# Vision transformer layer: retention, routed experts, shared class token row

A Trainium2 kernel in raw Bass, and a series of changes to it. Each change is traced through the code, then its result is given.

Phase 1 walks 16 images of two 512-token blocks, does the projection, normalisation, retention and routing, and writes `n_dram`, `r_dram` and `c_dram`; the class token takes one extra row, `CLS` = 32. Phase 2 loads each block back and runs eight experts on it, with float32r high and low parts standing in for float32. There the tensor engine's `first` fills `pair[0]` and `pair[1]`, the scalar engine applies `gelu`, the vector engine takes the low part, and `biases` and `second` fill `pair[2]` and `pair[3]` in turn for the vector engine to add into `acc` and then `total`. Counting semaphores order all of it: `y_added` starts at `HEAD` = 1 and gains `USES` = 9 per block, one from `start_sum` and eight from `add_y`, and `y_mm` gains nine per block from `biases` and `second`.

## The inputs

The reference program's inputs, by name, type and shape:

~~~text
x: float32 [16, 512, 512, 1]
cls_tok: float32 [1, 1, 256]
L0_tok_pos_emb: float32 [4096, 64]
L0_tok_dense_w: float32 [256, 256]
L0_tok_dense_b: float32 [256]
L0_attn_W_Q: float32 [256, 256]
L0_attn_W_K: float32 [256, 256]
L0_attn_W_V: float32 [256, 256]
L0_ffn_router_w: float32 [8, 256]
L0_ffn_w1: float32 [8, 256, 256]
L0_ffn_b1: float32 [8, 256]
L0_ffn_w2: float32 [8, 256, 256]
L0_ffn_b2: float32 [8, 256]
~~~

## The kernel

This version passes the check below. Parts that the changes do not touch are left out, as marked.

~~~python
from contextlib import ExitStack
import numpy as np
import concourse.bass as bass
from concourse import mybir
F32 = mybir.dt.float32
F32R = mybir.dt.float32r
U32 = mybir.dt.uint32
ALU = mybir.AluOpType
ACT = mybir.ActivationFunctionType
AX = mybir.AxisListType
P = 128
IMG, PATCH = 512, 16
B = 16
D = 256
KC = D // P
S = (IMG // PATCH) ** 2
TILES = 4
W = TILES * P
NJ = S // W
NB = B * NJ
E = 8
GAMMA = 0.96875
DECAY = GAMMA ** P
EPS = 1e-5
CLS = NB
def vit_kernel(nc, x_fm, pos_fm, dense_w, dense_b, cls_rows, wq, wk, wv, router_fm, w1, b1_fm, w2, b2,
               rope, mask, ident, iota, lo_rows, out):
    n_dram = nc.dram_tensor("n_fm", [NB + 1, P, KC, W], F32, kind="Internal").ap()
    r_dram = nc.dram_tensor("residual", [NB + 1, P, TILES, D], F32, kind="Internal").ap()
    c_dram = nc.dram_tensor("combine_fm", [NB + 1, 3 * E, W], F32, kind="Internal").ap()
    top = ExitStack()
    with top:
        def sem(name):
            return top.enter_context(nc.semaphore(name))
        def wait(eng, s, value):
            if not isinstance(value, int) or value > 0:
                eng.wait_ge(s, value)
        pair = [top.enter_context(nc.psum_tensor(f"pair{n}", [P, 2, 512], F32)) for n in range(4)]
        combine = top.enter_context(nc.sbuf_tensor("combine", [P, NB + 1, TILES, E], F32))
        n_stored = [sem(f"n_stored{j}") for j in range(NJ)]
        r_stored = [sem(f"r_stored{j}") for j in range(NJ)]
        c_stored = [sem(f"c_stored{j}") for j in range(NJ)]
        cls_stored = sem("cls_stored")
        phase1(nc, top, sem, wait, pair, combine, n_stored, r_stored, c_stored, cls_stored, n_dram, r_dram,
               c_dram, x_fm, pos_fm, dense_w, dense_b, cls_rows, wq, wk, wv, router_fm, rope, mask, ident, iota)
        phase2(nc, top, sem, wait, pair, combine, n_dram, r_dram, c_dram, w1, b1_fm, w2, b2, lo_rows, out)
def phase1(nc, top, sem, wait, pair, combine, n_stored, r_stored, c_stored, cls_stored, n_dram, r_dram, c_dram,
           x_fm, pos_fm, dense_w, dense_b, cls_rows, wq, wk, wv, router_fm, rope, mask, ident, iota):
    ctx = ExitStack()
    with ctx:
        def sb(name, shape, dt=F32):
            return ctx.enter_context(nc.sbuf_tensor(name, shape, dt))
# ... lines 53 to 83 left out
        z_sb = sb("z_sb", [P, NJ * TILES, KC, D])
        nt_sb = sb("nt_sb", [P, NJ, KC, W])
        r_sb = sb("r_sb", [P, NJ, TILES, D])
        ct_sb = sb("ct_sb", [3 * E, NJ, W])
        lg = sb("lg", [P, TILES, E])
        top8 = sb("top8", [P, TILES, 8])
# ... lines 90 to 107 left out
        s0 = sb("s0", [P, 1])
        loaded = sem("loaded")
        x_loaded = [sem(f"x_loaded{j}") for j in range(NJ)]
        half_set = sem("half_set")
# ... lines 112 to 119 left out
        at_mm, a_hi_done, a_lo_done = sem("at_mm"), sem("a_hi_done"), sem("a_lo_done")
        q_mm, k_mm, v_mm = sem("q_mm"), sem("k_mm"), sem("v_mm")
        rope_mult, rope_done = sem("rope_mult"), sem("rope_done")
        v_done = sem("v_done")
        s_mm, p_done = sem("s_mm"), sem("p_done")
        kt_mm, kt_done = sem("kt_mm"), sem("kt_done")
        dz_mm, z_done = sem("dz_mm"), sem("z_done")
        o_mm, h1_done = sem("o_mm"), sem("h1_done")
        r_done = sem("r_done")
        nt_mm, nt_done = sem("nt_mm"), sem("nt_done")
        lg_mm, lg_done = sem("lg_mm"), sem("lg_done")
        top_done, idx_done = sem("top_done"), sem("idx_done")
        below_done, expo_done = sem("below_done"), sem("expo_done")
        route = sem("route")
        ct_mm, ct_done = sem("ct_mm"), sem("ct_done")
        cls_mm, cls_qkv, cls_state = sem("cls_mm"), sem("cls_qkv"), sem("cls_state")
        cls_score, shares_done, split_hi = sem("cls_score"), sem("shares_done"), sem("split_hi")
        apart = sem("apart")
        LOADS = 13 * 16
        ROUTE = 13
        CLS_STORES = 16 * 3 * TILES
        def parity(j, d):
            return (j + d) % NJ
        def image(i, j, d):
            return i + (j + d) // NJ
        def lives(i, j, d):
            return not isinstance(i, int) or 0 <= NJ * i + j + d < NB
        def own(i, j, d=0):
            return NJ * i + j + d + 1
        def both(i, j, d=0):
            return own(i, j, d) + 1
        def states_through(i, j, d=0):
            last = NJ * TILES - 1
            return last * image(i, j, d) + (last if parity(j, d) == NJ - 1 else TILES * (parity(j, d) + 1))
        def state_tiles(j):
            return range(TILES - 1 if j == NJ - 1 else TILES)
        def wait_apart(eng, s, count):
            eng.wait_ge(s, count)
            eng.sem_inc(apart, 1)
        def schedule(eng, turn):
            for j in range(NJ):
                turn(0, j)
            with eng.Fori(1, B - 1) as i:
                for j in range(NJ):
                    turn(i, j)
            for i in (B - 1, B):
                for j in range(NJ):
                    turn(i, j)
        block = ctx.enter_context(nc.Block())
        @block.sync
        def _(sp):
            for dst, src in ((ident_sb[:, :], ident), (mask_sb[:, :], mask), (iota_sb[:, :], iota),
                             (h0[:, 0, 0, :], cls_rows), (router_sb[:, :, :], router_fm),
                             (dense_sb[:, :, :], dense_w.rearrange("(k p) n -> p k n", p=P)),
                             (bias_sb[:, :], dense_b), (pos_sb[:, :, :], pos_fm),
                             (qkv_sb[:, 0, :, :], wq.rearrange("(k p) n -> p k n", p=P)),
                             (qkv_sb[:, 1, :, :], wk.rearrange("(k p) n -> p k n", p=P)),
                             (qkv_sb[:, 2, :, :], wv.rearrange("(k p) n -> p k n", p=P)),
                             (rope_sb[:, 0:2, :, :], rope[:, 0:2]), (rope_sb[:, 2:4, :, :], rope[:, 2:4])):
                sp.dma_start(dst, src).then_inc(loaded, 16)
            def load_x(i, j):
                wait(sp, h0_mm, 2 * own(i, j, -2))
                sp.dma_start(x_sb[:, j, :, :], x_fm[bass.ds(NJ * i + j, 1)].rearrange("a p k t -> (a p) k t"))\
                    .then_inc(x_loaded[j], 16)
            def store_n(i, j):
                wait(sp, nt_done, 2 * both(i, j))
                sp.dma_start(n_dram[bass.ds(NJ * i + j, 1)].rearrange("a p k t -> (a p) k t"), nt_sb[:, j, :, :])\
                    .then_inc(n_stored[j], 16)
            def store_r(i, j):
                wait(sp, r_done, both(i, j))
                sp.dma_start(r_dram[bass.ds(NJ * i + j, 1)].rearrange("a p c n -> (a p) c n"), r_sb[:, j, :, :])\
                    .then_inc(r_stored[j], 16)
            def store_c(i, j):
                wait(sp, ct_done, both(i, j))
                sp.dma_start(c_dram[bass.ds(NJ * i + j, 1)].rearrange("a p t -> (a p) t"), ct_sb[:, j, :])\
                    .then_inc(c_stored[j], 16)
            load_x(0, 0)
            load_x(0, 1)
            sp.wait_ge(nt_done, 2)
            sp.wait_ge(r_done, 1)
            sp.wait_ge(ct_done, 1)
            for c in range(TILES):
                tile = slice(c * P, (c + 1) * P)
                sp.dma_start(n_dram[CLS, :, :, tile], nt_sb[:, 1, :, 0:P]).then_inc(cls_stored, 16)
                sp.dma_start(r_dram[CLS, :, c, :], r_sb[:, 1, 0, :]).then_inc(cls_stored, 16)
                sp.dma_start(c_dram[CLS, :, tile], ct_sb[:, 1, 0:P]).then_inc(cls_stored, 16)
            def turn(i, j):
                if lives(i, j, 2):
                    load_x(image(i, j, 2), j)
                if lives(i, j, -1):
                    store_r(image(i, j, -1), parity(j, -1))
                    store_n(image(i, j, -1), parity(j, -1))
                if lives(i, j, -2):
                    store_c(image(i, j, -2), j)
            schedule(sp, turn)
            sp.wait_ge(cls_stored, CLS_STORES)
            for j in range(NJ):
                for stored in (n_stored, r_stored, c_stored):
                    sp.wait_ge(stored[j], 16 * B)
        @block.tensor
        def _(pe):
            def split_product(dst, x, w, x_stationary):
                passes = [(k, a, b) for k in range(KC) for a, b in ((0, 1), (1, 0), (0, 0))]
                for n, (k, a, b) in enumerate(passes):
                    lhs, rhs = (x[a](k), w[b](k)) if x_stationary else (w[b](k), x[a](k))
                    mm = pe.matmul(dst, lhs, rhs, start=(n == 0), stop=(n == len(passes) - 1))
                return mm
            def half_bank(buf, c, width=D):
                return buf[:, c // 2, (c % 2) * D:(c % 2) * D + width]
            def transpose_tiles(src, dst, ready, base, tiles, done):
                for k in range(KC):
                    for c in range(tiles):
                        if k == 0:
                            pe.wait_ge(ready, base + c + 1)
                        mm = pe.transpose(dst[:, k, c * P:(c + 1) * P], src[:, c, k * P:(k + 1) * P], ident_sb[:, :])
                    mm.then_inc(done, 1)
            def project(i, j):
                pe.wait_ge(x_loaded[j], 16 * (i + 1))
                wait(pe, rope_mult, 2 * own(i, j, -1) - 1)
                for c in range(TILES):
                    for k in range(KC):
                        mm = pe.matmul(half_bank(pair[0], c), x_sb[:, j, k, c * P:(c + 1) * P], dense_sb[:, k, :],
                                       start=(k == 0), stop=(k == KC - 1))
                    if c % 2:
                        mm.then_inc(h0_mm, 1)
            def transpose_a(i, j):
                wait(pe, h1_done, 2 * both(i, j, -2))
                transpose_tiles(a_sb, pair[3], normed[0], TILES * own(i, j, -1) + 1, TILES, at_mm)
            def qkv(i, j):
# ... lines 249 to 253 left out
                for m, (dst, done) in enumerate(((pair[0], q_mm), (pair[1], k_mm))):
                    if m == 1:
                        wait(pe, z_done, states_through(i, j, -2) + 2 if lives(i, j, -1) else 0)
                    for f in range(KC):
                        w = [lambda k, half=half: half[:, m, k, f * P:(f + 1) * P] for half in (qkv_hi, qkv_lo)]
# ... lines 259 to 289 left out
            def retention(i, j):
# ... lines 291 to 293 left out
                for c in range(TILES):
                    if c > 0 or j > 0:
                        pe.wait_ge(z_done, states_through(i, j, -1) + c)
                    for k in range(KC):
# ... lines 298 to 302 left out
            def transpose_n(i, j):
                if lives(i, j, 2):
                    pe.wait_ge(h0_done, 2 * own(i, j, 2))
                else:
                    pe.wait_ge(rope_mult, 2 * NB)
                    pe.wait_ge(nt_done, 2 * both(i, j, -1))
                transpose_tiles(n_sb, pair[0], normed[1], TILES * own(i, j, -1) + 1, TILES, nt_mm)
            def logits(src, tiles):
                for c in range(tiles):
                    for k in range(KC):
                        mm = pe.matmul(pair[3][:, 0, c * E:(c + 1) * E], src[:, k, c * P:(c + 1) * P],
                                       router_sb[:, k, :], start=(k == 0), stop=(k == KC - 1))
                mm.then_inc(lg_mm, 1)
            def transpose_shares(tiles):
                for c in range(tiles):
                    mm = pe.transpose(pair[3][0:3 * E, 1, c * P:(c + 1) * P],
                                      c3[:, c, :, :].rearrange("p a e -> p (a e)").bitcast(F32), ident_sb[:, :])
                mm.then_inc(ct_mm, 1)
            pe.wait_ge(loaded, LOADS)
            for c in range(S // P):
                for k in range(KC):
# ... lines 324 to 343 left out
            pe.wait_ge(cls_state, 1)
            logits(nt_sb[:, 1, :, :], 1)
            project(0, 0)
            pe.wait_ge(route, ROUTE)
# ... lines 348 to 350 left out
            transpose_a(0, 0)
            def turn(i, j):
                if lives(i, j, 0):
                    qkv(i, j)
                if lives(i, j, -1):
                    retention(image(i, j, -1), parity(j, -1))
                if lives(i, j, 1):
                    project(image(i, j, 1), parity(j, 1))
                if lives(i, j, 0):
                    scores(i, j)
                if lives(i, j, 1):
                    transpose_a(image(i, j, 1), parity(j, 1))
                if lives(i, j, -1):
                    transpose_n(image(i, j, -1), parity(j, -1))
                if lives(i, j, 0):
                    state_steps(i, j)
                if lives(i, j, 1) and lives(i, j, -1):
                    pe.wait_ge(a_hi_done, 2 * both(i, j, 1))
                    pe.wait_ge(a_lo_done, 2 * both(i, j, 1))
                if lives(i, j, -1):
                    pe.wait_ge(nt_done, 2 * both(i, j, -1))
                    logits(nt_sb[:, parity(j, -1), :, :], TILES)
                if lives(i, j, -2):
                    pe.wait_ge(route, ROUTE * both(i, j, -2))
                    pe.wait_ge(ct_done, both(i, j, -3))
                    transpose_shares(TILES)
            schedule(pe, turn)
        @block.scalar
        def _(act):
            def copy_banks(dst, src, need, count, done):
                for m in range(2):
                    act.wait_ge(need, count + m + 1)
                    act.activation(dst(m), src[:, m, :], ACT.Copy).then_inc(done, 1)
            def split_a(i, j):
                wait(act, v_mm, 2 * own(i, j, -1))
                copy_banks(lambda m: a_hi[:, m, :], pair[3], at_mm, 2 * both(i, j, -1), a_hi_done)
            def copy_v(i, j):
                wait(act, o_mm, 2 * own(i, j, -2))
                copy_banks(lambda m: v_sb[:, j, 2 * m:2 * m + 2, :].rearrange("p c n -> p (c n)"), pair[2], v_mm,
                           2 * own(i, j, -1), v_done)
            def copy_kt(i, j):
                wait(act, dz_mm, states_through(i, j, -1))
                copy_banks(lambda m: kt_sb[:, 2 * m:2 * m + 2, :].rearrange("p c n -> p (c n)"), pair[2], kt_mm,
                           2 * own(i, j, -1), kt_done)
            def cls_is_stored(i, j):
                if j == 1 and isinstance(i, int):
                    act.wait_ge(cls_stored, CLS_STORES)
            def copy_n(i, j):
                wait(act, n_stored[j], 16 * i)
                cls_is_stored(i, j)
                wait(act, lg_mm, both(i, j, -2))
                copy_banks(lambda m: nt_sb[:, j, m, :], pair[0], nt_mm, 2 * both(i, j, -1), nt_done)
            def exps(tiles, turn_no):
                act.wait_ge(below_done, turn_no + 1)
                act.activation(expo[:, 0:tiles, :], below[:, 0:tiles, :], ACT.Exp).then_inc(expo_done, 1)
            def copy_shares(i, j):
                wait(act, c_stored[j], 16 * i)
                cls_is_stored(i, j)
                act.wait_ge(ct_mm, both(i, j))
                act.activation(ct_sb[:, j, :], pair[3][0:3 * E, 1, :], ACT.Copy).then_inc(ct_done, 1)
            for m in range(2):
                act.wait_ge(at_mm, m + 1)
# ... lines 413 to 420 left out
            for m in range(2):
                act.wait_ge(nt_mm, m + 1)
                act.activation(nt_sb[:, 1, m, 0:P], pair[0][:, m, 0:P], ACT.Copy).then_inc(nt_done, 1)
            exps(1, 0)
            act.wait_ge(ct_mm, 1)
            act.activation(ct_sb[:, 1, 0:P], pair[3][0:3 * E, 1, 0:P], ACT.Copy).then_inc(ct_done, 1)
            split_a(0, 0)
            def turn(i, j):
                if lives(i, j, 0):
                    copy_v(i, j)
                if lives(i, j, -2):
                    exps(TILES, both(i, j, -3))
                if lives(i, j, 0):
                    copy_kt(i, j)
                if lives(i, j, 1):
                    split_a(image(i, j, 1), parity(j, 1))
                if lives(i, j, -1):
                    copy_n(image(i, j, -1), parity(j, -1))
                if lives(i, j, -2):
                    copy_shares(image(i, j, -2), j)
            schedule(act, turn)
        @block.vector
        def _(dve):
# ... lines 444 to 457 left out
            def two_tiles(buf, m):
                return buf[:, 2 * m:2 * m + 2, :].rearrange("p c n -> p (c n)")
            def add_position(i, j):
                wait(dve, h1_done, 2 * both(i, j, -2))
                for m in range(2):
                    dve.wait_ge(h0_mm, 2 * own(i, j, -1) + m + 1)
                    dve.tensor_tensor(two_tiles(h0[:, j, :, :], m), pair[0][:, m, :],
                                      two_tiles(posw, 2 * j + m), ALU.add).then_inc(h0_done, 1)
                dve.wait_ge(h0_done, 2 * own(i, j))
                norm(0, h0[:, j, :, :], a_sb, TILES, both(i, j, -1), lambda: dve.wait_ge(at_mm, 2 * both(i, j, -1)))
            def low_a(i, j):
                wait(dve, v_mm, 2 * own(i, j, -1))
                for m in range(2):
                    dve.wait_ge(a_hi_done, 2 * both(i, j, -1) + m + 1)
                    dve.tensor_tensor(a_lo[:, m, :], pair[3][:, m, :], a_hi[:, m, :].bitcast(F32), ALU.subtract)\
                        .then_inc(a_lo_done, 1)
            def rotate(i, j, m):
                src, mm = ((pair[0], q_mm), (pair[1], k_mm))[m]
                wait(dve, rope_done, 2 * own(i, j, -1) + m)
                dve.wait_ge(mm, 2 * own(i, j))
                for dst, table in ((by_cos, 2 * m), (by_sin, 2 * m + 1)):
                    ins = dve.tensor_tensor(dst[:, :, :], src[:, :, :],
                                            rope_sb[:, table, j:j + 1, :].to_broadcast([P, 2, W]), ALU.mult)
                ins.then_inc(rope_mult, 1)
            def masked(i, j):
                dve.wait_ge(s_mm, own(i, j))
                wait(dve, o_mm, 2 * own(i, j, -1))
                dve.tensor_tensor(p_sb[:, :, :], pair[1][:, 0, :].rearrange("p (c n) -> p c n", c=TILES),
                                  mask_sb[:, :].unsqueeze(1).to_broadcast([P, TILES, P]), ALU.mult)\
                    .then_inc(p_done, 1)
# ... lines 488 to 496 left out
            def after_retention(i, j):
                dve.wait_ge(r_done, both(i, j, -1))
                for m in range(2):
                    dve.wait_ge(o_mm, 2 * own(i, j, -1) + m + 1)
                    dve.tensor_tensor(two_tiles(h1, m), pair[3][:, m, :], two_tiles(h0[:, j, :, :], m), ALU.add)\
                        .then_inc(h1_done, 1)
                dve.wait_ge(h1_done, 2 * both(i, j))
                norm(1, h1, n_sb, TILES, both(i, j, -1), lambda: dve.wait_ge(nt_mm, 2 * both(i, j, -1)))
            def take_logits(tiles, turn_no):
                dve.wait_ge(lg_mm, turn_no + 1)
                dve.tensor_copy(lg[:, 0:tiles, :], pair[3][:, 0, 0:tiles * E].rearrange("p (c e) -> p c e", e=E))\
                    .then_inc(lg_done, 1)
            def router(tiles, turn_no, kept):
                T = slice(0, tiles)
                shape = [P, tiles, E]
                taken = [ROUTE * turn_no]
                def step(ins):
                    ins.then_inc(route, 1)
                    taken[0] = taken[0] + 1
                def steps_landed():
                    dve.wait_ge(route, taken[0])
# ... lines 518 to 559 left out
            dve.memset(half[:, :], -0.5).then_inc(half_set, 1)
            dve.wait_ge(loaded, LOADS)
            norm(0, h0[:, 0, :, :], a_sb, 1, 0, lambda: None)
            dve.wait_ge(posw_mm, 1)
# ... lines 564 to 580 left out
            take_logits(1, 0)
            router(1, 0, combine[:, CLS, 0:1, :])
            dve.wait_ge(posw_done, 1)
            add_position(0, 0)
            low_a(0, 0)
            def turn(i, j):
                if lives(i, j, -2):
                    take_logits(TILES, both(i, j, -3))
                if lives(i, j, 0):
                    rotate(i, j, 0)
                    rotate(i, j, 1)
                if lives(i, j, -2):
                    router(TILES, both(i, j, -3),
                           combine[:, bass.ds(NJ * i + j - 2, 1), :, :].rearrange("p a c e -> p (a c) e"))
                if lives(i, j, -1):
                    after_retention(image(i, j, -1), parity(j, -1))
                if lives(i, j, 1):
                    add_position(image(i, j, 1), parity(j, 1))
                if lives(i, j, 0):
                    masked(i, j)
                if lives(i, j, 1):
                    low_a(image(i, j, 1), parity(j, 1))
                if lives(i, j, 0):
                    states(i, j)
            schedule(dve, turn)
        @block.gpsimd
        def _(pool):
            def inverse_deviation(which, tiles, turn_no):
                wait_apart(pool, moments_done[which], turn_no + 1)
                pool.tensor_scalar(var_eps[which][:, 0:tiles], moments[which][:, 0:tiles, 1], EPS, None, ALU.add)\
                    .then_inc(var_done[which], 1)
                pool.wait_ge(var_done[which], turn_no + 1)
                pool.tensor_tensor(rstd[which][:, 0:tiles], var_eps[which][:, 0:tiles], half[:, 0:tiles], ALU.pow)\
                    .then_inc(rstd_done[which], 1)
            def rotate(i, j, m):
                if m == 0:
                    wait(pool, o_mm, 2 * own(i, j, -2))
                    dst = q_sb[:, j, :, :]
                else:
                    wait(pool, kt_mm, 2 * own(i, j, -1))
                    dst = k_sb[:, :, :]
                pool.wait_ge(rope_mult, 2 * own(i, j, -1) + m + 1)
                pool.tensor_tensor(dst[:, 0, :], by_cos[:, 0, :], by_sin[:, 1, :], ALU.subtract)
                pool.tensor_tensor(dst[:, 1, :], by_cos[:, 1, :], by_sin[:, 0, :], ALU.add).then_inc(rope_done, 1)
            def residual(i, j):
                wait(pool, r_stored[j], 16 * i)
                if j == 1 and isinstance(i, int):
                    pool.wait_ge(cls_stored, CLS_STORES)
                pool.wait_ge(normed[1], TILES * own(i, j) + 1)
                pool.tensor_tensor(r_sb[:, j, :, :], h1[:, :, :], n_sb[:, :, :], ALU.add).then_inc(r_done, 1)
            pool.wait_ge(half_set, 1)
            inverse_deviation(0, 1, 0)
            pool.wait_ge(loaded, LOADS)
            whole = "p m k n -> p (m k n)"
            pool.tensor_scalar(qkv_hi[:, :, :, :].rearrange(whole), qkv_sb[:, :, :, :].rearrange(whole), 1.0, 0.0,
                               ALU.mult, ALU.add).then_inc(split_hi, 1)
            pool.wait_ge(split_hi, 1)
            pool.tensor_tensor(qkv_lo[:, :, :, :].rearrange(whole), qkv_sb[:, :, :, :].rearrange(whole),
                               qkv_hi[:, :, :, :].rearrange(whole).bitcast(F32), ALU.subtract).then_inc(qkv_split, 1)
            inverse_deviation(1, 1, 0)
            pool.wait_ge(normed[1], 1)
            pool.tensor_tensor(r_sb[:, 1, 0, :], h1[:, 0, :], n_sb[:, 0, :], ALU.add).then_inc(r_done, 1)
            inverse_deviation(0, TILES, 1)
            def turn(i, j):
                if lives(i, j, 0):
                    rotate(i, j, 0)
                    rotate(i, j, 1)
                if lives(i, j, -1):
                    inverse_deviation(1, TILES, both(i, j, -2))
                if lives(i, j, 1):
                    inverse_deviation(0, TILES, both(i, j, 0))
                if lives(i, j, -1):
                    residual(image(i, j, -1), parity(j, -1))
            schedule(pool, turn)
def phase2(nc, top, sem, wait, pair, combine, n_dram, r_dram, c_dram, w1, b1_fm, w2, b2_rows, lo_rows, out):
    ctx = ExitStack()
    with ctx:
        def sb(name, shape, dt=F32):
            return ctx.enter_context(nc.sbuf_tensor(name, shape, dt))
# ... lines 660 to 673 left out
        c_in = sb("c_in", [3 * E, NJ, W], F32R)
        g = sb("g", [P, 2, KC, W])
        g_hi = sb("g_hi", [P, 2, KC, W], F32R)
        g_lo = sb("g_lo", [P, 2, KC, W], F32R)
        share = sb("share", [P, TILES, E])
        acc = sb("acc", [P, TILES, D])
        total = sb("total", [P, TILES, D])
        weights_in, small_in = sem("weights_in"), sem("small_in")
        w_hi_done, w_split = sem("w_hi_done"), sem("w_split")
        b2_steps = sem("b2_steps")
        block_in = [sem(f"block_in{j}") for j in range(NJ)]
        n_hi_done, n_lo_done = sem("n_hi_done"), sem("n_lo_done")
        h_mm, gelu_done, g_hi_done, g_lo_done = sem("h_mm"), sem("gelu_done"), sem("g_hi_done"), sem("g_lo_done")
        y_mm, share_done, y_added = sem("y_mm"), sem("share_done"), sem("y_added")
        out_stored = sem("out_stored")
        LOADS = 3 * 16
        USES = E + 1
        HEAD = 1
        def schedule(eng, turn):
            with eng.Fori(0, B) as i:
                for j in range(NJ):
                    turn(i, j)
            turn(B, 0)
        def blocks(i, j):
            return NJ * i + j
        def is_cls(i):
            return isinstance(i, int)
        block = ctx.enter_context(nc.Block())
        @block.sync
        def _(sp):
            def load(i, j):
                at = bass.ds(NJ * i + j, 1)
                sp.dma_start(n_in[:, j, :, :], n_dram[at].rearrange("a p k t -> (a p) k t")).then_inc(block_in[j], 16)
                sp.dma_start(c_in[:, j, :].bitcast(F32), c_dram[at].rearrange("a p t -> (a p) t"))\
                    .then_inc(block_in[j], 16)
                sp.dma_start(r_in[:, j, :, :], r_dram[at].rearrange("a p c n -> (a p) c n")).then_inc(block_in[j], 16)
            load(0, 0)
            for m in range(3):
                sp.dma_start(b2_sb[m * E:(m + 1) * E, :], b2_rows).then_inc(small_in, 16)
            sp.dma_start(rows_sb[:, :], lo_rows).then_inc(small_in, 16)
            sp.dma_start(b1_sb[:, :, :], b1_fm).then_inc(small_in, 16)
            for e in range(E):
                for m, w in enumerate((w1, w2)):
                    sp.dma_start(raw[:, e, m, :, :], w[e].rearrange("(k p) n -> p k n", p=P)).then_inc(weights_in, 16)
            with sp.Fori(0, B) as i:
                for j in range(NJ):
                    sp.wait_ge(y_added, HEAD + USES * blocks(i, j))
                    load(i + (j + 1) // NJ, (j + 1) % NJ)
                    sp.wait_ge(y_added, HEAD + USES * (blocks(i, j) + 1))
                    sp.dma_start(out[bass.ds(i, 1), 1 + j * W:1 + (j + 1) * W, :]
                                 .rearrange("a (c p) n -> p (a c) n", p=P), total[:, :, :]).then_inc(out_stored, 16)
            sp.wait_ge(y_added, HEAD + USES * (NB + 1))
            sp.dma_start(out[:, 0, :], total[0:B, 0, :]).then_inc(out_stored, 16)
            sp.wait_ge(out_stored, 16 * (NB + 1))
        @block.tensor
        def _(pe):
            def first(i, j, e, width=W):
                s = E * blocks(i, j) + e
                if e == 0:
                    pe.wait_ge(n_hi_done, blocks(i, j) + 1)
                    pe.wait_ge(n_lo_done, blocks(i, j) + 1)
                pe.wait_ge(w_split, 2 * e + 1)
                wait(pe, gelu_done, 2 * (s - 1))
                for f in range(KC):
                    n = 0
                    for k in range(KC):
                        for wt, x in ((w_lo, n_hi), (w_hi, n_lo), (w_hi, n_hi)):
                            mm = pe.matmul(pair[e % 2][:, f, 0:width], wt[:, e, 0, k, f * P:(f + 1) * P],
                                           x[:, j, k, 0:width], start=(n == 0), stop=(n == 3 * KC - 1))
                            n += 1
                    mm.then_inc(h_mm, 1)
            def half_bank(j, use, c):
                return pair[2 + (j + use) % 2][:, c // 2, (c % 2) * D:(c % 2) * D + D]
            def biases(i, j, tiles):
                pe.wait_ge(block_in[j], LOADS * (i + 1))
                pe.wait_ge(b2_steps, 4)
                pe.wait_ge(y_added, HEAD + USES * blocks(i, j) - 1)
                for c in range(tiles):
                    mm = pe.matmul(half_bank(j, 0, c), c_in[:, j, c * P:(c + 1) * P], b2_3[:, :],
                                   start=True, stop=True)
                mm.then_inc(y_mm, 1)
            def second(i, j, e, tiles):
                s = E * blocks(i, j) + e
                pe.wait_ge(g_lo_done, s + 1)
                pe.wait_ge(w_split, 2 * e + 2)
                pe.wait_ge(y_added, HEAD + USES * blocks(i, j) + e)
                for c in range(tiles):
                    n = 0
                    for k in range(KC):
                        for x, wt in ((g_hi, w_lo), (g_lo, w_hi), (g_hi, w_hi)):
                            mm = pe.matmul(half_bank(j, e + 1, c), x[:, e % 2, k, c * P:(c + 1) * P],
                                           wt[:, e, 1, k, :], start=(n == 0), stop=(n == 3 * KC - 1))
                            n += 1
                mm.then_inc(y_mm, 1)
            first(0, 0, 0)
            def turn(i, j):
                width, tiles = (P, 1) if is_cls(i) else (W, TILES)
                for e in range(E):
                    if e + 1 < E:
                        first(i, j, e + 1, width)
                    elif not is_cls(i):
                        first(i + (j + 1) // NJ, (j + 1) % NJ, 0)
                    if e == 0:
                        biases(i, j, tiles)
                    second(i, j, e, tiles)
            schedule(pe, turn)
        @block.scalar
        def _(act):
            def high_n(i, j):
                act.wait_ge(block_in[j], LOADS * (i + 1))
                act.activation(n_hi[:, j, :, :], n_in[:, j, :, :], ACT.Copy).then_inc(n_hi_done, 1)
            def gelu(i, j, e, width=W):
                s = E * blocks(i, j) + e
                wait(act, g_lo_done, s - 1)
                for f in range(KC):
                    act.wait_ge(h_mm, 2 * s + f + 1)
                    act.activation(g[:, e % 2, f, 0:width], pair[e % 2][:, f, 0:width], ACT.Gelu,
                                   bias=b1_sb[:, e, f:f + 1]).then_inc(gelu_done, 1)
                if e >= 2:
                    act.wait_ge(y_mm, USES * blocks(i, j) + e)
                else:
                    wait(act, y_mm, USES * blocks(i, j) - 1 + e if not isinstance(i, int) or i > 0 else 0)
                act.wait_ge(gelu_done, 2 * s + 2)
                act.activation(g_hi[:, e % 2, :, 0:width], g[:, e % 2, :, 0:width], ACT.Copy).then_inc(g_hi_done, 1)
            act.wait_ge(small_in, 16 * 5)
            high_n(0, 0)
            gelu(0, 0, 0)
            def turn(i, j):
                for e in range(1, E):
                    gelu(i, j, e, P if is_cls(i) else W)
                    if e == 4 and not is_cls(i):
                        high_n(i + (j + 1) // NJ, (j + 1) % NJ)
                if not is_cls(i):
                    gelu(i + (j + 1) // NJ, (j + 1) % NJ, 0)
            schedule(act, turn)
        @block.vector
        def _(dve):
            def low_n(i, j):
                dve.wait_ge(n_hi_done, blocks(i, j) + 1)
                dve.tensor_tensor(n_lo[:, j, :, :], n_in[:, j, :, :], n_hi[:, j, :, :].bitcast(F32), ALU.subtract)\
                    .then_inc(n_lo_done, 1)
            def low_g(i, j, e, width=W):
                s = E * blocks(i, j) + e
                dve.wait_ge(g_hi_done, s + 1)
                dve.tensor_tensor(g_lo[:, e % 2, :, 0:width], g[:, e % 2, :, 0:width],
                                  g_hi[:, e % 2, :, 0:width].bitcast(F32), ALU.subtract).then_inc(g_lo_done, 1)
            def whole_bank(buf, m):
                return buf[:, 2 * m:2 * m + 2, :].rearrange("p c n -> p (c n)")
            def start_sum(i, j, tiles):
                at = CLS if is_cls(i) else NJ * i + j
                dve.wait_ge(y_mm, USES * blocks(i, j) + 1)
                dve.wait_ge(y_added, HEAD + USES * blocks(i, j))
                if tiles == 1:
                    dve.tensor_tensor(acc[:, 0, :], pair[2 + j % 2][:, 0, 0:D], r_in[:, j, 0, :], ALU.add)\
                        .then_inc(y_added, 1)
                else:
                    ins = dve.tensor_tensor(acc[:, :, :].rearrange("p (m c) n -> p m (c n)", m=2),
                                            pair[2 + j % 2][:, :, :],
                                            r_in[:, j, :, :].rearrange("p (m c) n -> p m (c n)", m=2), ALU.add)
                    ins.then_inc(y_added, 1)
                dve.tensor_copy(share[:, 0:tiles, :],
                                combine[:, bass.ds(at, 1), 0:tiles, :].rearrange("p a c e -> p (a c) e"))\
                    .then_inc(share_done, 1)
                dve.wait_ge(share_done, blocks(i, j) + 1)
            def add_y(i, j, e, tiles):
                dve.wait_ge(y_mm, USES * blocks(i, j) + e + 2)
                dve.wait_ge(y_added, HEAD + USES * blocks(i, j) + e + 1)
                dst = acc
                if e == E - 1:
                    wait(dve, out_stored, 16 * blocks(i, j))
                    dst = total
                for c in range(tiles):
                    ins = dve.scalar_tensor_tensor(
                        dst[:, c, :], pair[2 + (j + e + 1) % 2][:, c // 2, (c % 2) * D:(c % 2) * D + D],
                        share[:, c, e:e + 1], acc[:, c, :], ALU.mult, ALU.add)
                ins.then_inc(y_added, 1)
            dve.nop().then_inc(y_added, HEAD)
            dve.wait_ge(small_in, 16 * 5)
            dve.tensor_copy(b2_hi[:, :], b2_sb[:, :]).then_inc(b2_steps, 1)
            dve.wait_ge(b2_steps, 1)
            dve.tensor_tensor(b2_low[:, :], b2_sb[:, :], b2_hi[:, :].bitcast(F32), ALU.subtract).then_inc(b2_steps, 1)
            dve.tensor_scalar(b2_top[:, :], b2_hi[:, :].bitcast(F32), rows_sb[:, 0:1], None, ALU.mult)\
                .then_inc(b2_steps, 1)
            dve.wait_ge(b2_steps, 3)
            dve.scalar_tensor_tensor(b2_3[:, :], b2_low[:, :], rows_sb[:, 1:2], b2_top[:, :], ALU.mult, ALU.add)\
                .then_inc(b2_steps, 1)
            low_n(0, 0)
            low_g(0, 0, 0)
            def turn(i, j):
                width, tiles = (P, 1) if is_cls(i) else (W, TILES)
                for e in range(E):
                    if e + 1 < E:
                        low_g(i, j, e + 1, width)
                    elif not is_cls(i):
                        low_g(i + (j + 1) // NJ, (j + 1) % NJ, 0)
                    if e == 0:
                        start_sum(i, j, tiles)
                    add_y(i, j, e, tiles)
                    if e == 4 and not is_cls(i):
                        low_n(i + (j + 1) // NJ, (j + 1) % NJ)
            schedule(dve, turn)
        @block.gpsimd
        def _(pool):
            for e in range(E):
                for m in range(2):
                    n = 2 * e + m
                    pool.wait_ge(weights_in, 16 * 2 * E)
                    src = raw[:, e, m, :, :]
                    pool.tensor_scalar(w_hi[:, e, m, :, :], src, 1.0, 0.0, ALU.mult, ALU.add).then_inc(w_hi_done, 1)
                    pool.wait_ge(w_hi_done, n + 1)
                    pool.tensor_tensor(w_lo[:, e, m, :, :], src, w_hi[:, e, m, :, :].bitcast(F32), ALU.subtract)\
                        .then_inc(w_split, 1)
_INS = ("x_fm", "pos_fm", "dense_w", "dense_b", "cls_rows", "wq", "wk", "wv", "router_fm", "w1", "b1_fm", "w2",
        "b2", "rope", "mask", "ident", "iota", "lo_rows")
def _patches(img):
    n, g = img.shape[0], IMG // PATCH
    return img.reshape(n, g, PATCH, g, PATCH).transpose(0, 2, 4, 1, 3).reshape(n, D, S)
def _tables():
    inv_freq = (np.float32(1.0) / np.float32(10000.0) ** (np.arange(0, D, 2, dtype=np.float32) / np.float32(D)))
    angle = (inv_freq[:, None] * np.arange(1, S + 1, dtype=np.float32)[None, :]).astype(np.float64)
    at = np.arange(S) % P
    grow, fall = GAMMA ** (at + 1.0), GAMMA ** (P - 1.0 - at)
    rope = np.stack([np.cos(angle) * grow, np.sin(angle) * grow, np.cos(angle) * fall, np.sin(angle) * fall], axis=1)
    j, i = np.arange(P)[:, None], np.arange(P)[None, :]
    mask = np.where(j <= i, GAMMA ** -float(P), 0.0)
    lo = np.repeat([0.0, 1.0, 0.0], E)
    return {
        "rope": rope.reshape(P, 4, NJ, W).astype(np.float32),
        "mask": mask.astype(np.float32),
# ... lines 903 to 906 left out
def kernel(**inputs):
    import numpy as _np
    import concourse.bacc as _bacc
    from concourse import mybir as _mybir
    from concourse.bass_utils import run_bass_kernel_spmd as _run
    a = {k: _np.asarray(v) for k, v in inputs.items()}
    halves = _np.concatenate([_np.arange(0, D, 2), _np.arange(1, D, 2)])
    x = _patches(a["x"].reshape(B, IMG, IMG)).reshape(B, KC, P, NJ, W).transpose(0, 3, 2, 1, 4).reshape(NB, P, KC, W)
    g = IMG // 8
    pos = a["L0_tok_pos_emb"].reshape(g, g, 8, 8).transpose(0, 2, 1, 3).reshape(1, IMG, IMG)
# ... lines 917 to 934 left out
    for name in _INS:
        v = _np.ascontiguousarray(given[name])
        arrays[name] = v
        args[name] = nc.dram_tensor(name, v.shape, _mybir.dt.from_np(v.dtype), kind="ExternalInput").ap()
    out = nc.dram_tensor("out", (B, S + 1, D), _mybir.dt.float32, kind="ExternalOutput").ap()
    vit_kernel(nc, out=out, **args)
    r = _run(nc, [arrays], core_ids=[0])
    return r.results[0]["out"]
~~~

## The check

Each version is built for the chip and then run in the instruction-level simulator with its race detector on. The run must end, and the outputs must be finite and agree with the reference within bounds. A version can fail by a data race (a PSUM bank conflict among them), a semaphore race, a deadlock, NaN or inf, wrong values, a read of memory that it has not written, or a refusal by the build. The simulator fills memory that was never written with NaN and refuses most reads of bytes that still belong to an earlier tile.

## Change 1, to the kernel above

~~~diff
--- before.py
+++ after.py
@@ -688,16 +688,17 @@
         out_stored = sem("out_stored")
         LOADS = 3 * 16
         USES = E + 1
-        HEAD = 1
         def schedule(eng, turn):
-            with eng.Fori(0, B) as i:
+            for j in range(NJ):
+                turn(0, j)
+            with eng.Fori(1, B) as i:
                 for j in range(NJ):
                     turn(i, j)
             turn(B, 0)
         def blocks(i, j):
             return NJ * i + j
         def is_cls(i):
-            return isinstance(i, int)
+            return isinstance(i, int) and i == B
         block = ctx.enter_context(nc.Block())
         @block.sync
         def _(sp):
@@ -715,14 +716,16 @@
             for e in range(E):
                 for m, w in enumerate((w1, w2)):
                     sp.dma_start(raw[:, e, m, :, :], w[e].rearrange("(k p) n -> p k n", p=P)).then_inc(weights_in, 16)
-            with sp.Fori(0, B) as i:
-                for j in range(NJ):
-                    sp.wait_ge(y_added, HEAD + USES * blocks(i, j))
-                    load(i + (j + 1) // NJ, (j + 1) % NJ)
-                    sp.wait_ge(y_added, HEAD + USES * (blocks(i, j) + 1))
-                    sp.dma_start(out[bass.ds(i, 1), 1 + j * W:1 + (j + 1) * W, :]
-                                 .rearrange("a (c p) n -> p (a c) n", p=P), total[:, :, :]).then_inc(out_stored, 16)
-            sp.wait_ge(y_added, HEAD + USES * (NB + 1))
+            def turn(i, j):
+                if is_cls(i):
+                    return
+                wait(sp, y_added, USES * blocks(i, j))
+                load(i + (j + 1) // NJ, (j + 1) % NJ)
+                sp.wait_ge(y_added, USES * (blocks(i, j) + 1))
+                sp.dma_start(out[bass.ds(i, 1), 1 + j * W:1 + (j + 1) * W, :]
+                             .rearrange("a (c p) n -> p (a c) n", p=P), total[:, :, :]).then_inc(out_stored, 16)
+            schedule(sp, turn)
+            sp.wait_ge(y_added, USES * (NB + 1))
             sp.dma_start(out[:, 0, :], total[0:B, 0, :]).then_inc(out_stored, 16)
             sp.wait_ge(out_stored, 16 * (NB + 1))
         @block.tensor
@@ -747,7 +750,7 @@
             def biases(i, j, tiles):
                 pe.wait_ge(block_in[j], LOADS * (i + 1))
                 pe.wait_ge(b2_steps, 4)
-                pe.wait_ge(y_added, HEAD + USES * blocks(i, j) - 1)
+                wait(pe, y_added, USES * blocks(i, j) - 1)
                 for c in range(tiles):
                     mm = pe.matmul(half_bank(j, 0, c), c_in[:, j, c * P:(c + 1) * P], b2_3[:, :],
                                    start=True, stop=True)
@@ -756,7 +759,7 @@
                 s = E * blocks(i, j) + e
                 pe.wait_ge(g_lo_done, s + 1)
                 pe.wait_ge(w_split, 2 * e + 2)
-                pe.wait_ge(y_added, HEAD + USES * blocks(i, j) + e)
+                wait(pe, y_added, USES * blocks(i, j) + e)
                 for c in range(tiles):
                     n = 0
                     for k in range(KC):
@@ -822,7 +825,7 @@
             def start_sum(i, j, tiles):
                 at = CLS if is_cls(i) else NJ * i + j
                 dve.wait_ge(y_mm, USES * blocks(i, j) + 1)
-                dve.wait_ge(y_added, HEAD + USES * blocks(i, j))
+                wait(dve, y_added, USES * blocks(i, j))
                 if tiles == 1:
                     dve.tensor_tensor(acc[:, 0, :], pair[2 + j % 2][:, 0, 0:D], r_in[:, j, 0, :], ALU.add)\
                         .then_inc(y_added, 1)
@@ -837,7 +840,7 @@
                 dve.wait_ge(share_done, blocks(i, j) + 1)
             def add_y(i, j, e, tiles):
                 dve.wait_ge(y_mm, USES * blocks(i, j) + e + 2)
-                dve.wait_ge(y_added, HEAD + USES * blocks(i, j) + e + 1)
+                dve.wait_ge(y_added, USES * blocks(i, j) + e + 1)
                 dst = acc
                 if e == E - 1:
                     wait(dve, out_stored, 16 * blocks(i, j))
@@ -847,7 +850,6 @@
                         dst[:, c, :], pair[2 + (j + e + 1) % 2][:, c // 2, (c % 2) * D:(c % 2) * D + D],
                         share[:, c, e:e + 1], acc[:, c, :], ALU.mult, ALU.add)
                 ins.then_inc(y_added, 1)
-            dve.nop().then_inc(y_added, HEAD)
             dve.wait_ge(small_in, 16 * 5)
             dve.tensor_copy(b2_hi[:, :], b2_sb[:, :]).then_inc(b2_steps, 1)
             dve.wait_ge(b2_steps, 1)
~~~

The change peels the first image out of the second phase's loop, drops `HEAD` and its opening increment from every `y_added` count, and narrows `is_cls` to `i == B`. Two things are to be checked: whether every `y_added` threshold, skipped ones included, still names the addition it guards, and whether `gelu` in the peeled turns rewrites `g_hi` only after the matmuls reading it have finished.

Each block adds nine to `y_added`. With b = `blocks(i, j)`, the count is 9b + 1 after `start_sum` and 9b + e + 2 after `add_y` of expert e. `add_y` waits for 9b + e + 1, the sum before it. `start_sum` and the load wait for 9b, the previous block's e = 7, and the `out` store waits for 9(b + 1). `second` waits for 9b + e, the reader of the buffer two uses back. `biases` waits for 9b - 1, the previous block's e = 6, last reader of `pair[2 + j % 2]`. Only block 0 skips, at 0 or -1, where phase 2 has no earlier user. `is_cls(0)` is false, so image 0 keeps four tiles.

At `i` = 0, `gelu` skips `y_mm` for e < 2. In block 0 these are the first writes of both `g_hi` halves. In block 1, e = 0 waits for `h_mm` 17 and 18 from `first(0, 1, 0)`, queued behind `second(0, 0, 6)`; e = 1 waits for 19 and 20, queued behind `second(0, 0, 7)`. Matmuls complete in program order by the Trainium skill's tensor engine page, so both readers have finished.

Verdict: it passes the check.

Result: the version passed the check.

## Change 2, on top of change 1

This one passes the check and is taken as given; a later change starts from it.

~~~diff
--- before.py
+++ after.py
@@ -795,7 +795,7 @@
                 if e >= 2:
                     act.wait_ge(y_mm, USES * blocks(i, j) + e)
                 else:
-                    wait(act, y_mm, USES * blocks(i, j) - 1 + e if not isinstance(i, int) or i > 0 else 0)
+                    wait(act, y_mm, USES * blocks(i, j) - 1 + e)
                 act.wait_ge(gelu_done, 2 * s + 2)
                 act.activation(g_hi[:, e % 2, :, 0:width], g[:, e % 2, :, 0:width], ACT.Copy).then_inc(g_hi_done, 1)
             act.wait_ge(small_in, 16 * 5)
~~~

## Change 3, on top of change 2

~~~diff
--- before.py
+++ after.py
@@ -698,7 +698,7 @@
         def blocks(i, j):
             return NJ * i + j
         def is_cls(i):
-            return isinstance(i, int) and i == B
+            return isinstance(i, int)
         block = ctx.enter_context(nc.Block())
         @block.sync
         def _(sp):
~~~

The change makes `is_cls` true for every Python integer `i`, while `schedule` still peels the turns of image 0 with integer indices. Two things are to be checked: whether the turns of image 0 process their full width and tiles with their own `combine` rows, and whether sync still issues the loads and `out` stores that later `block_in` and `out_stored` waits count on.

`schedule` calls `turn(0, 0)` and `turn(0, 1)` with the integer 0, so `is_cls(0)` is now true in both. Each takes `width, tiles = (P, 1)`, and `start_sum` reads `combine` row `CLS` instead of rows 0 and 1. On the scalar engine `if e == 4 and not is_cls(i)` drops `high_n(0, 1)`, so `n_hi[:, 1]` is not written. The tensor engine still enters `turn(0, 1)` and issues `first(0, 1, 1, P)`. With e = 1 that call passes over the `n_hi_done` wait, and its `gelu_done` threshold, 2 * (9 - 1) = 16, is met by block 0's eight `gelu` calls. Its first matmul reads `n_hi[:, 1, 0, 0:128]`, bytes last held by phase 1's buffers. The simulator refuses that read; a chip would multiply leftovers.

Sync's `turn` returns at once for image 0, so `load(0, 1)`, `load(1, 0)` and two `out` stores disappear. `biases(0, 1)` would then wait for `block_in[1]` at 48, while the first load into that slot stands behind `y_added` at 18. That deadlock comes second, because `first` precedes `biases` in the turn.

Verdict: it reads memory that it has not written, or goes out of bounds.

Result: the version read memory that it had not written, or went out of bounds.

~~~text
RuntimeError: Attempt to read data for sbuf tensor n_hi (id: 78) accessed memory that's potentially conflicting with
  - v_sb (line 52, 
~~~

## Change 4, to the kernel above

~~~diff
--- before.py
+++ after.py
@@ -837,7 +837,7 @@
                 dve.wait_ge(share_done, blocks(i, j) + 1)
             def add_y(i, j, e, tiles):
                 dve.wait_ge(y_mm, USES * blocks(i, j) + e + 2)
-                dve.wait_ge(y_added, HEAD + USES * blocks(i, j) + e + 1)
+                dve.wait_ge(y_added, USES * blocks(i, j) + e + 1)
                 dst = acc
                 if e == E - 1:
                     wait(dve, out_stored, 16 * blocks(i, j))
~~~

The change drops `HEAD` from the `y_added` wait in `add_y`, lowering its threshold by one, while the opening `nop` still adds `HEAD`. Two things are to be checked: whether the write of `acc` by the preceding `add_y` has landed before the next `add_y` reads it, and whether the write of `acc` by `start_sum` has landed before `add_y` with `e == 0` reads it.

The `nop` leaves `y_added` at 1, `start_sum` of block 0 makes it 2, and `add_y` with e = 0 makes it 3 after its last tile. `add_y` with e = 1 now waits for 0 + 1 + 1 = 2, which `start_sum` has already supplied. Its other wait, `y_mm` at 3, is `second(0, 0, 1)`, which needs `y_added` at 2 and `g_lo_done` at 2, both earlier than e = 0's sum. So no semaphore places the write of `acc[:, c, :]` by e = 0 before e = 1 reads it, and the detector finds a data race.

For e = 0 the threshold is 1, met by the `nop`, so `y_added` no longer covers `start_sum`. There the `tensor_copy` into `share` follows the write of `acc`, and `dve.wait_ge(share_done, blocks(i, j) + 1)` waits for that copy, which holds this place.

The Trainium skill's vector page gives one intervening vector op as enough to remove such a stale read, and the other tiles and `low_g` intervene here. By that measurement a chip would read fresh data at e = 1; for this pair the detector's rule is what breaks.

Verdict: it fails with a data race.

Result: the version failed with a data race.

~~~text
RaceCondition: Single-core race (core 0)
READ(acc) without proper synchronization with prior op WRITE(acc) which is DVE instruction #2114, but this READ is only synchronized with DVE instructions through #2113.
Prior Instruction I-4194 : DVE TensorScalarPtr wait:S[y_added]>=R[DVE_tmp_4175] out=[dt.float32@acc_set:[[1024, 128], [1, 256]]] in=[dt.float32@pair3_set:[[1024, 128], [1, 256]], dt.float32@share_set:[[32, 128], [1, 1]], dt.float32@acc_set:[[1024, 128], [1, 256]]] op0=AluOpType.mult reverse0=False op1=AluOpType.add reverse1=False apply_transpose=False is_tensor_scalar_addr=False is_scalar_tensor_tensor=True is_tensor_tensor_scan=False negate_second_output=False 
[cut]
~~~
